# A change to a kernel

A Trainium2 kernel in Tile for eight cores. Each change is traced through the code before it is run; then its result is given, and at the end why.

## The inputs

From the reference program:

~~~python
kernel_name = 'mk_prb_d1_jaxref_r2_a3d7d2'
~~~

The reference program's inputs, by name, type and shape, before any split over the cores:

~~~text
L0_attn_x: bfloat16 [4, 2048, 512]
L0_attn_g: bfloat16 [512]
L0_attn_Wqkv: bfloat16 [512, 1536]
L0_attn_Wo: bfloat16 [512, 512]
L0_ffn_wg: bfloat16 [512, 128]
L0_ffn_we: bfloat16 [128, 512, 512]
~~~

## The kernel

This version passes the check below.

~~~python
import ml_dtypes
import numpy as np
import concourse.bass as bass
import concourse.tile as tile
from concourse import mybir
from concourse.libnrt import ArmIdentity, get_dma_mask_from_physical
F32 = mybir.dt.float32
BF = mybir.dt.bfloat16
F16 = mybir.dt.float16
I32 = mybir.dt.int32
U32 = mybir.dt.uint32
ALU = mybir.AluOpType
ACTF = mybir.ActivationFunctionType
AX = mybir.AxisListType
GROUPS = [list(range(8))]
SCALE = 1.0 / (32.0 ** 0.5)
SHIFT = 20.0
RC = 224
def input_shard_spec():
    return {"L0_ffn_we": (("core_a", "core_b", "hbm"), None, None)}
def _consts():
    i = np.arange(128)
    h = np.zeros((128, 6, 128), np.float16)
    h[:, 0] = i[None, :]
    h[:, 1] = np.eye(128)
    h[:, 2] = i[None, :] > i[:, None]
    h[:, 3] = (i[None, :] > i[:, None]) & (i[None, :] // 8 == i[:, None] // 8)
    h[:, 4] = 1
    h[:, 5] = i[None, :] <= i[:, None]
    ir = np.zeros((16, 8, 32), np.float16)
    for r in range(8):
        ir[:, r, :16] = 1024 * r * np.eye(16)
        ir[:, r, 16:] = RC * r * np.eye(16)
    b = np.concatenate([np.eye(128), np.ones((128, 128))], 1).astype(ml_dtypes.bfloat16)
    tok = (i[:, None] + 128 * np.arange(8)[None, :]).astype(np.float32)
    m = np.repeat((i[None, :] < i[:, None]).astype(np.int8)[:, None, :], 4, 1)
    return h, ir, b, tok, m
def kernel(tc, ins, outs):
    nc = tc.nc
    xf = ins["L0_attn_x"].rearrange("b s d -> (b s) d")
    out = outs[0].rearrange("b s d -> (b s) d")
    g_d, wqkv_d, wo_d = ins["L0_attn_g"], ins["L0_attn_Wqkv"], ins["L0_attn_Wo"]
    wg_d, we_d = ins["L0_ffn_wg"], ins["L0_ffn_we"]
    pid = nc.partition_id()
    with tc.sbuf_pool(name="per", bufs=1) as per, \
         tc.sbuf_pool(name="wk", bufs=3) as wk, \
         tc.tile_pool(name="dr", bufs=1, space=bass.MemoryType.DRAM) as dr, \
         tc.psum_pool(name="psS", bufs=2) as psS, \
         tc.psum_pool(name="psT", bufs=1) as psT, \
         tc.psum_pool(name="psM", bufs=2) as psM, \
         tc.psum_pool(name="psO", bufs=1) as psO:
        def P(shape, dt, name):
            return per.tile(shape, dt, name=name, tag=name)
        wep_cm = tc.sbuf_pool(name="wep", bufs=6)
        wep = wep_cm.__enter__()
        wyb_cm = tc.sbuf_pool(name="wyb", bufs=1)
        wyb = wyb_cm.__enter__()
        ea_cm = tc.sbuf_pool(name="ea", bufs=1)
        ea = ea_cm.__enter__()
        def E(shape, dt, name):
            return ea.tile(shape, dt, name=name, tag=name)
        x9 = P([128, 9, 512], BF, "x9")
        warm = E([1, 1], F32, "warm")
        nc.vector.memset(warm[:], 0.0)
        nc.scalar.activation(out=warm[:], in_=warm[:], func=ACTF.Exp)
        wg = E([128, 4, 129], BF, "wg")
        nc.scalar.dma_start(out=wg[:, :, 0:128], in_=wg_d[:, :].rearrange("(c p) e -> p c e", p=128))
        h_np, ir_np, b_np, tok_np, m_np = _consts()
        cb = P([128, 256], BF, "cb")
        nc.scalar.dma_start(out=cb[:], in_=nc.inline_tensor(b_np, name="const_b")[:, :])
        pidu = P([128, 1], U32, "pidu")
        nc.gpsimd.dma_start(out=pidu[:], in_=nc.partition_id_tensor[:, :].to_broadcast([128, 1]))
        ch = P([128, 6, 128], F16, "ch")
        nc.gpsimd.dma_start(out=ch[:], in_=nc.inline_tensor(h_np, name="const_h")[:, :, :])
        tokL = P([128, 8], F32, "tokL")
        nc.gpsimd.dma_start(out=tokL[:], in_=nc.inline_tensor(tok_np, name="const_tok")[:, :])
        IR = E([16, 8, 32], F16, "IR")
        nc.gpsimd.dma_start(out=IR[:], in_=nc.inline_tensor(ir_np, name="const_ir")[:, :, :])
        msk = P([128, 4, 128], mybir.dt.int8, "msk")
        nc.gpsimd.dma_start(out=msk[:], in_=nc.inline_tensor(m_np, name="const_m")[:, :, :])
        for a, b in ((1, 3), (3, 5), (5, 7), (7, 9)):
            n = (b - a) * 128
            nc.sync.dma_start(
                out=x9[:, a:b, :],
                in_=xf[bass.ds(pid * 1024 + (a - 1) * 128, n), :].rearrange("(t p) d -> p t d", p=128))
        last = nc.sync.dma_start(out=x9[:, 0, :], in_=xf[bass.ds(((pid * 8 + 63) % 64) * 128, 128), :])
        gb = P([128, 4], BF, "gb")
        wqr = E([128, 4, 1536], BF, "wqr")
        wo = P([128, 4, 512], BF, "wo")
        with tc.issue_after(last.ins):
            with nc.allow_non_contiguous_dma(reason="512 gains, once"):
                nc.sync.dma_start(out=gb[:], in_=g_d[:].rearrange("(c p) -> p c", p=128))
            nc.sync.dma_start(out=wqr[:], in_=wqkv_d[:, :].rearrange("(c p) e -> p c e", p=128))
            lastw = nc.sync.dma_start(out=wo[:], in_=wo_d[:, :].rearrange("(c p) e -> p c e", p=128))
        zero = E([128, 512], BF, "zero")
        nc.vector.memset(zero[:], 0.0)
        SBs = [dr.tile([8 * RC, 512], BF, name=f"SB{h}") for h in range(2)]
        wes = []
        with tc.issue_after(lastw.ins):
            def we_load(e):
                we = wep.tile([128, 4, 512], BF, name="we", tag="we")
                with tc.issue_after(lastw.ins):
                    nc.sync.dma_start(out=we[:], in_=we_d[e, :, :].rearrange("(c p) f -> p c f", p=128))
                return we
            for e in range(16):
                wes.append(we_load(e) if e < 6 else (lambda e=e: we_load(e)))
            zfs = [nc.sync.dma_start(out=S[:].rearrange("(p k) d -> p k d", p=128), in_=zero[:].unsqueeze(1).to_broadcast([128, RC // 16, 512]))
                   for S in SBs]
        idb, onesb = cb[:, 0:128], cb[:, 128:256]
        iota, idh, up, bd, ones, lo = (ch[:, k, :] for k in range(6))
        nc.vector.memset(wg[:, :, 128:129], -1.0 / 512.0)
        csum = E([128, 128], F32, "csum")
        pcs = psM.tile([128, 128], F32, name="pcs", tag="mm")
        for c in range(4):
            nc.tensor.matmul(pcs[:], lhsT=onesb, rhs=wg[:, c, 0:128], start=c == 0, stop=c == 3)
        nc.vector.tensor_copy(out=csum[:], in_=pcs[:])
        lg = E([128, 8, 128], F32, "lg")
        mx = E([128, 8, 8], F32, "mx")
        ix = P([128, 8, 8], U32, "ix")
        ixf = P([128, 8, 2], F32, "ixf")
        M = E([128, 8, 2, 128], F16, "M")
        MT = E([128, 8, 2, 128], F16, "MT")
        MV = E([128, 8, 2, 2, 128], F16, "MV")
        negm = P([128, 9], F32, "negm")
        rl = P([128, 8, 2], F32, "rl")
        pcn = psO.tile([1, 256], F32, name="pcn", tag="o")
        xts, pgs = [None] * 8, [None] * 2
        def tr(t):
            pt = psS.tile([128, 4, 128], BF, name="ptx", tag="s", padded_shape=[128, 16, 128])
            for c in range(4):
                nc.tensor.transpose(pt[:, c, :], x9[:, t + 1, c * 128:(c + 1) * 128], idb)
            xts[t] = wk.tile([128, 4, 128], BF, name="xt", tag="xt")
            nc.scalar.copy(out=xts[t][:], in_=pt[:])
        def top(a):
            lps = []
            for t in (a, a + 1):
                lp = psM.tile([128, 129], F32, name="lp", tag="mm")
                for c in range(4):
                    nc.tensor.matmul(lp[:], lhsT=xts[t][:, c, :], rhs=wg[:, c, :], start=c == 0, stop=c == 3)
                lps.append(lp)
            for t in (a, a + 1):
                nc.vector.scalar_tensor_tensor(out=lg[:, t, :], in0=csum[:], scalar=lps[t - a][:, 128:129], in1=lps[t - a][:, 0:128],
                                               op0=ALU.mult, op1=ALU.add)
                nc.vector.tensor_copy(out=negm[:, t + 1:t + 2], in_=lps[t - a][:, 128:129])
            for t in (a, a + 1):
                nc.vector.max(out=mx[:, t, :], in_=lg[:, t, :])
            for t in (a, a + 1):
                nc.vector.max_index(out=ix[:, t, :], in_max=mx[:, t, :], in_values=lg[:, t, :])
            nc.vector.tensor_copy(out=ixf[:, a:a + 2, :], in_=ix[:, a:a + 2, 0:2])
            for t in (a, a + 1):
                for c in range(2):
                    m = nc.vector.tensor_scalar(out=M[:, t, c, :], in0=iota, scalar1=ixf[:, t, c:c + 1], scalar2=None, op0=ALU.is_equal)
                    nc.gpsimd.tensor_scalar(out=MV[:, t, c, 0, :], in0=M[:, t, c, :], scalar1=tokL[:, t:t + 1], scalar2=None, op0=ALU.mult)
            return m
        def count(t):
            nc.tensor.matmul(pcn[:], lhsT=ones[:, 0:1], rhs=M[:, t].rearrange("p c e -> p (c e)"), start=t == 0, stop=t == 7)
        def rank(t):
            pr = psT.tile([128, 256], F32, name="pr", tag="tr")
            for j in range(t + 1):
                nc.tensor.matmul(pr[:], lhsT=up if j == t else ones, rhs=M[:, j].rearrange("p c e -> p (c e)"), start=j == 0, stop=j == t)
            for c in range(2):
                junk = wk.tile([128, 128], F16, name="junk", tag="junk")
                nc.vector.scalar_tensor_tensor(out=junk[:], in0=pr[:, c * 128:(c + 1) * 128], scalar=1.0, in1=M[:, t, c, :],
                                               op0=ALU.mult, op1=ALU.mult, accum_out=rl[:, t, c:c + 1])
        pmts = []
        def mtr(q):
            pm = psS.tile([128, 4, 128], F16, name="pmt", tag="s", padded_shape=[128, 16, 128])
            for k in range(4 * q, 4 * q + 4):
                nc.tensor.transpose(pm[:, k - 4 * q, :], M[:, k // 2, k % 2, :], idh)
            nc.scalar.copy(out=MT[:, 2 * q:2 * q + 2].rearrange("p t c e -> p (t c) e"), in_=pm[:])
        cnt = E([1, 258], F16, "cnt")
        nc.vector.memset(cnt[:, 256:258], 0.0)
        cnta = E([1, 8, 258], F16, "cnta")
        tot = E([1, 16], F32, "tot")
        wlt = E([1, 8, 4], F16, "wlt")
        pidf = P([128, 1], F32, "pidf")
        nc.vector.tensor_copy(out=pidf[:], in_=pidu[:])
        nc.vector.memset(wlt[:], 0.0)
        nc.vector.tensor_scalar(out=wlt[:, :, 0], in0=iota[0:1, 0:8], scalar1=pidf[0:1, :], scalar2=None, op0=ALU.is_lt)
        nc.vector.tensor_scalar(out=wlt[:, :, 3], in0=iota[0:1, 0:8], scalar1=pidf[0:1, :], scalar2=None, op0=ALU.is_lt)
        nc.vector.memset(wlt[:, :, 1], 1.0)
        nco = E([128, 3, 2], F16, "nco")
        nc.vector.memset(nco[:, 2, 0:1], 0.0)
        offs = E([128, 2], F16, "offs")
        pos = P([128, 16], F32, "pos")
        rlv = rl[:].rearrange("p t c -> p (t c)")
        with tc.manual_schedule(engines={mybir.EngineType.PE, mybir.EngineType.DVE}):
            tr(0)
            tr(1)
            for p in range(4):
                if p < 3:
                    tr(2 * p + 2)
                if p:
                    rank(2 * p - 2)
                if p < 3:
                    tr(2 * p + 3)
                lastm = top(2 * p)
                if p:
                    rank(2 * p - 1)
                    count(2 * p - 2)
                    count(2 * p - 1)
                if p > 1:
                    mtr(p - 2)
            count(6)
            count(7)
            lasta = nc.scalar.copy(out=cnt[:, 0:256], in_=pcn[:])
            nc.vector.tensor_reduce(out=tot[:], in_=pcn[:].rearrange("p (k o e) -> p o k e", k=2, o=16), axis=AX.XY, op=ALU.add)
            nc.vector.tensor_reduce(out=cnt[:, 256:257], in_=tot[:], axis=AX.X, op=ALU.max)
            pnc = psM.tile([128, 2], F32, name="pnc", tag="mm")
            for c in range(2):
                for t in range(8):
                    nc.tensor.matmul(pnc[:, c:c + 1], lhsT=M[:, t, c, :], rhs=ones[:, 0:1], start=t == 0, stop=t == 7)
            rank(6)
            mtr(2)
            nc.vector.tensor_copy(out=nco[:, 0, :], in_=pnc[:, 0:1].to_broadcast([128, 2]))
            nc.vector.tensor_copy(out=nco[:, 1, :], in_=pnc[:, 1:2].to_broadcast([128, 2]))
            nc.vector.tensor_copy(out=nco[:, 2, 1:2], in_=pnc[:, 0:1])
            rank(7)
            mtr(3)
            pof = psO.tile([128, 2], F32, name="pof", tag="o")
            nc.tensor.matmul(pof[:], lhsT=bd, rhs=nco[:, 0, :], start=True, stop=False)
            nc.tensor.matmul(pof[:], lhsT=bd, rhs=nco[:, 1, :], start=False, stop=False)
            nc.tensor.matmul(pof[:], lhsT=idh, rhs=nco[:, 2, :], start=False, stop=True)
            nc.vector.tensor_copy(out=offs[:], in_=pof[:])
            plo = psO.tile([128, 16], F32, name="plo", tag="o")
            for k in range(16):
                nc.tensor.matmul(plo[:, k:k + 1], lhsT=MT[:, k // 2, k % 2, :], rhs=offs[:, k % 2:k % 2 + 1], start=True, stop=True)
            nc.vector.scalar_tensor_tensor(out=pos[:], in0=plo[:], scalar=1.0, in1=rlv, op0=ALU.add, op1=ALU.add)
            far = E([128, 16], F32, "far")
            nc.vector.tensor_scalar(out=far[:], in0=pos[:], scalar1=float(RC), scalar2=16384.0, op0=ALU.is_gt, op1=ALU.mult)
            nc.vector.tensor_tensor(out=pos[:], in0=pos[:], in1=far[:], op=ALU.add)
            for k in range(0, 16, 2):
                nc.vector.tensor_scalar(out=MV[:, k // 2, 0, 1, :], in0=M[:, k // 2, 0, :], scalar1=pos[:, k:k + 1], scalar2=None, op0=ALU.mult)
                nc.scalar.activation(out=MV[:, k // 2, 1, 1, :], in_=M[:, k // 2, 1, :], func=ACTF.Copy, scale=pos[:, k + 1:k + 2])
        with tc.collective(replica_groups=GROUPS, shared_outs=[cnta[:]], sems=1) as cc:
            (rs,) = cc.sems
            inc = cc.remote_dma_broadcast_einops(cnta[:], cnt[:], remote_sem=rs, repeat="R p f -> S p R f")
            cc.wait_inc(rs, inc, acquire=[cnta[:]])
        pba = psO.tile([128, 2], F32, name="pba", tag="o")
        for r in range(8):
            nc.tensor.matmul(pba[:], lhsT=cnta[0:1, r, 0:128], rhs=wlt[0:1, r, 0:2], start=r == 0, stop=False)
        for r in range(8):
            nc.tensor.matmul(pba[:], lhsT=cnta[0:1, r, 128:256], rhs=wlt[0:1, r, 2:4], start=False, stop=r == 7)
        basec = E([128, 2], F16, "basec")
        nc.vector.tensor_copy(out=basec[:], in_=pba[:])
        plc = psO.tile([128, 16], F32, name="plc", tag="o")
        for k in range(16):
            nc.tensor.matmul(plc[:, k:k + 1], lhsT=MT[:, k // 2, k % 2, :], rhs=basec[:, k % 2:k % 2 + 1], start=True, stop=True)
        loc = P([128, 16], F32, "loc")
        nc.vector.tensor_tensor(out=loc[:], in0=plc[:], in1=rlv, op=ALU.add)
        pTa = psT.tile([128, 128], F32, name="pTa", tag="tr")
        pTb = psO.tile([128, 128], F32, name="pTb", tag="o")
        for k in range(16):
            oh = wk.tile([128, 128], F16, name="oh", tag="oh")
            nc.vector.tensor_scalar(out=oh[:], in0=iota, scalar1=loc[:, k:k + 1], scalar2=None, op0=ALU.is_equal)
            nc.tensor.matmul(pTa[:], lhsT=MV[:, k // 2, k % 2, 0, :], rhs=oh[:], start=k == 0, stop=k == 15)
            nc.tensor.matmul(pTb[:], lhsT=MV[:, k // 2, k % 2, 1, :], rhs=oh[:], start=k == 0, stop=k == 15)
        tb = E([128, 2, 128], F16, "tb")
        nc.scalar.copy(out=tb[:, 0, :], in_=pTa[:])
        nc.vector.tensor_copy(out=tb[:, 1, :], in_=pTb[:])
        tbr = E([16, 8, 256], F16, "tbr")
        with tc.collective(replica_groups=GROUPS, shared_outs=[tbr[:]], sems=1) as cc:
            (rs,) = cc.sems
            inc = cc.remote_dma_broadcast_einops(tbr[:], tb[:].rearrange("p a s -> p (a s)"), remote_sem=rs,
                                                 rearrange="R (S p) f -> S p R f")
            cc.wait_inc(rs, inc, acquire=[tbr[:]])
        occ = E([16, 8, 128], F16, "occ")
        nc.vector.tensor_scalar(out=occ[:], in0=tbr[:, :, 128:256], scalar1=0.0, scalar2=None, op0=ALU.is_gt)
        pix = psO.tile([128, 32], F32, name="pix", tag="o")
        for r in range(8):
            nc.tensor.matmul(pix[:], lhsT=occ[:, r, :], rhs=IR[:, r, :], start=r == 0, stop=False)
            nc.tensor.matmul(pix[:, 0:16], lhsT=tbr[:, r, 0:128], rhs=idh[0:16, 0:16], start=False, stop=False)
            nc.tensor.matmul(pix[:, 16:32], lhsT=tbr[:, r, 128:256], rhs=idh[0:16, 0:16], start=False, stop=r == 7)
        idx = P([128, 16], I32, "idx")
        nc.vector.tensor_copy(out=idx[:], in_=pix[:, 0:16])
        dix = P([128, 16], I32, "dix")
        nc.vector.tensor_scalar(out=dix[:], in0=pix[:, 16:32], scalar1=-1.0, scalar2=None, op0=ALU.add)
        tmax = E([1, 1], F32, "tmax")
        nc.vector.tensor_reduce(out=tmax[:], in_=cnta[:, :, 256:257].rearrange("p r o -> p (r o)"), axis=AX.X, op=ALU.max)
        fli = P([1, 1], I32, "fli")
        nc.vector.tensor_scalar(out=fli[:], in0=tmax[:], scalar1=float(RC), scalar2=None, op0=ALU.is_gt)
        tmh = E([1, 1], F16, "tmh")
        nc.vector.tensor_scalar(out=tmh[:], in0=tmax[:], scalar1=float(RC), scalar2=None, op0=ALU.is_gt)
        pfl = psO.tile([128, 1], F32, name="pfl", tag="o")
        nc.tensor.matmul(pfl[:], lhsT=ones[0:1, :], rhs=tmh[:], start=True, stop=True)
        flc = P([128, 1], F32, "flc")
        nc.vector.tensor_copy(out=flc[:], in_=pfl[:])
        own = P([128, 8, 2], U32, "own")
        nc.vector.tensor_scalar(out=own[:], in0=ix[:, :, 0:2], scalar1=4, scalar2=None, op0=ALU.logical_shift_right)
        half = P([128, 8, 2], U32, "half")
        nc.vector.tensor_scalar(out=half[:], in0=ix[:, :, 0:2], scalar1=3, scalar2=1, op0=ALU.logical_shift_right, op1=ALU.bitwise_and)
        rif = P([128, 16], F32, "rif")
        nc.vector.tensor_copy(out=rif[:], in_=own[:].rearrange("p t c -> p (t c)"))
        hfl = P([128, 16], F32, "hfl")
        nc.vector.tensor_copy(out=hfl[:], in_=half[:].rearrange("p t c -> p (t c)"))
        nc.vector.scalar_tensor_tensor(out=rif[:], in0=hfl[:], scalar=8.0, in1=rif[:], op0=ALU.mult, op1=ALU.add)
        nc.vector.scalar_tensor_tensor(out=rif[:], in0=rif[:], scalar=float(RC), in1=pos[:], op0=ALU.mult, op1=ALU.add)
        nc.vector.tensor_scalar(out=rif[:], in0=rif[:], scalar1=-1.0, scalar2=float(16 * RC - 1), op0=ALU.add, op1=ALU.min)
        cif = P([128, 16], F32, "cif")
        nc.vector.tensor_scalar(out=cif[:], in0=loc[:], scalar1=127.0, scalar2=float(16 * RC), op0=ALU.min, op1=ALU.add)
        nc.vector.scalar_tensor_tensor(out=cif[:], in0=ixf[:].rearrange("p t c -> p (t c)"), scalar=128.0, in1=cif[:], op0=ALU.mult, op1=ALU.add)
        nc.vector.tensor_tensor(out=cif[:], in0=cif[:], in1=rif[:], op=ALU.subtract)
        ci = P([128, 16], I32, "ci")
        nc.vector.scalar_tensor_tensor(out=ci[:], in0=cif[:], scalar=flc[:], in1=rif[:], op0=ALU.mult, op1=ALU.add)
        def rsq(o, v, eps, n):
            a = wk.tile([128, n], F32, name="rsa", tag="rsa")
            h = wk.tile([128, n], I32, name="rsh", tag="rsh")
            nc.vector.tensor_scalar(out=a[:], in0=v, scalar1=eps, scalar2=None, op0=ALU.add)
            nc.vector.tensor_scalar(out=h[:], in0=a[:].bitcast(I32), scalar1=1, scalar2=None, op0=ALU.arith_shift_right)
            nc.vector.tensor_scalar(out=o.bitcast(I32), in0=h[:], scalar1=-1.0, scalar2=float(0x5f3759df), op0=ALU.mult, op1=ALU.add)
            b = wk.tile([128, n], F32, name="rsb", tag="rsb")
            for _ in range(2):
                nc.vector.scalar_tensor_tensor(out=b[:], in0=o, scalar=-0.5, in1=o, op0=ALU.mult, op1=ALU.mult)
                nc.vector.tensor_tensor(out=b[:], in0=b[:], in1=a[:], op=ALU.mult)
                nc.vector.scalar_tensor_tensor(out=o, in0=b[:], scalar=1.5, in1=o, op0=ALU.add, op1=ALU.mult)
        mv = P([128, 9, 2], F32, "mv")
        rstd = P([128, 9], F32, "rstd")
        nmr = P([128, 9], F32, "nmr")
        ss = P([128, 9], F32, "ss")
        nms = P([128, 9], F32, "nms")
        tmp9 = P([128, 9], F32, "tmp9")
        ssq = P([128, 9], F32, "ssq")
        with tc.issue_after(lasta.ins):
            for i in range(1, 9):
                junk2 = wk.tile([128, 512], BF, name="junk2", tag="junk2", bufs=1)
                nc.scalar.activation(out=junk2[:], in_=x9[:, i, :], func=ACTF.Square, bias=negm[:, i:i + 1], accum_out=ssq[:, i:i + 1])
        with tc.issue_after(lastm.ins):
            st = wk.tile([128, 6], F32, name="st", tag="st")
            nc.vector.bn_stats(out=st[:], in_=x9[:, 0, :])
            nc.vector.bn_aggr(out=mv[:, 0, :], in_=st[:])
        va = mv[:, :, 1]
        nc.vector.tensor_scalar(out=mv[:, 1:9, 1], in0=ssq[:, 1:9], scalar1=1.0 / 512.0, scalar2=None, op0=ALU.mult)
        nc.vector.tensor_scalar(out=negm[:, 0:1], in0=mv[:, 0, 0:1], scalar1=-1.0, scalar2=None, op0=ALU.mult)
        rsq(rstd[:], va, 1e-5, 9)
        nc.vector.tensor_tensor(out=nmr[:], in0=negm[:], in1=rstd[:], op=ALU.mult)
        nc.vector.tensor_tensor(out=tmp9[:], in0=rstd[:], in1=rstd[:], op=ALU.mult)
        nc.vector.tensor_tensor(out=tmp9[:], in0=tmp9[:], in1=va, op=ALU.mult)
        rsq(ss[:], tmp9[:], 1e-6, 9)
        nc.vector.tensor_tensor(out=ss[:], in0=ss[:], in1=rstd[:], op=ALU.mult)
        nc.vector.tensor_tensor(out=nms[:], in0=negm[:], in1=ss[:], op=ALU.mult)
        gs = P([128, 4], F32, "gs")
        nc.vector.tensor_copy(out=gs[:], in_=gb[:])
        wq = P([128, 4, 1536], F16, "wq")
        for c in range(4):
            with tc.issue_after(lasta.ins):
                nc.scalar.activation(out=wq[:, c, :], in_=wqr[:, c, :], func=ACTF.Copy, scale=gs[:, c:c + 1])
        xaT = P([128, 4, 1152], F16, "xaT")
        for n, i in enumerate((1, 2, 3, 4, 5, 6, 7, 8, 0)):
            xa = wk.tile([128, 512], F16, name="xa", tag="xa")
            nc.gpsimd.tensor_scalar(out=xa[:], in0=x9[:, i, :], scalar1=ss[:, i:i + 1], scalar2=nms[:, i:i + 1],
                                    op0=ALU.mult, op1=ALU.add)
            pxa = psS.tile([128, 4, 128], F16, name="pxa", tag="s", padded_shape=[128, 16, 128])
            for c in range(4):
                nc.tensor.transpose(pxa[:, c, :], xa[:, c * 128:(c + 1) * 128], idh)
            nc.scalar.copy(out=xaT[:, :, i * 128:(i + 1) * 128], in_=pxa[:])
        nrv = P([128, 8], F32, "nrv")
        nc.vector.tensor_tensor(out=nrv[:], in0=mx[:, :, 0], in1=rstd[:, 1:9], op=ALU.mult)
        nc.vector.tensor_scalar(out=nrv[:], in0=nrv[:], scalar1=-1.0, scalar2=None, op0=ALU.mult)
        Zg = P([128, 8], F32, "Zg")
        for t in range(8):
            ej = wk.tile([128, 128], F32, name="ej", tag="ej")
            nc.scalar.activation(out=ej[:], in_=lg[:, t, :], func=ACTF.Exp, bias=nrv[:, t:t + 1], scale=rstd[:, t + 1:t + 2],
                                 accum_out=Zg[:, t:t + 1])
        p2 = P([128, 8], F32, "p2")
        nc.vector.tensor_tensor(out=p2[:], in0=mx[:, :, 1], in1=rstd[:, 1:9], op=ALU.mult)
        nc.vector.tensor_tensor(out=p2[:], in0=p2[:], in1=nrv[:], op=ALU.add)
        nc.scalar.activation(out=p2[:], in_=p2[:], func=ACTF.Exp)
        p1 = P([128, 8], F32, "p1")
        nc.vector.reciprocal(out=p1[:], in_=Zg[:])
        nc.vector.tensor_tensor(out=p2[:], in0=p2[:], in1=p1[:], op=ALU.mult)
        den = P([128, 8], F32, "den")
        nc.vector.tensor_tensor(out=den[:], in0=p1[:], in1=p2[:], op=ALU.add)
        nc.vector.tensor_scalar(out=den[:], in0=den[:], scalar1=1.1920928955078125e-07, scalar2=None, op0=ALU.max)
        nc.vector.reciprocal(out=den[:], in_=den[:])
        gw = P([128, 8, 2], F32, "gw")
        nc.vector.tensor_tensor(out=gw[:, :, 0], in0=p1[:], in1=den[:], op=ALU.mult)
        nc.vector.tensor_tensor(out=gw[:, :, 1], in0=p2[:], in1=den[:], op=ALU.mult)
        nc.vector.scalar_tensor_tensor(out=gw[:].rearrange("p t c -> p (t c)"), in0=loc[:], scalar=128.0, in1=gw[:].rearrange("p t c -> p (t c)"),
                                       op0=ALU.is_lt, op1=ALU.mult)
        ea_cm.__exit__(None, None, None)
        GB = dr.tile([16 * RC + 16384, 512], BF, name="GB")
        YB = wyb.tile([128, 16, 512], BF, name="YB", tag="YB")
        scat = []
        e0 = 0
        for n in (2, 2, 4, 4, 4):
            m2 = wk.tile([128, n, 2], F32, name="m2", tag="m2")
            r2 = wk.tile([128, n], F32, name="r2", tag="r2")
            pys = []
            for k in range(n):
                e = e0 + k
                G = wk.tile([128, 512], BF, name="G", tag="G", bufs=4)
                nc.gpsimd.indirect_dma_start(out=G[:], out_offset=None, in_=xf[:, :], in_offset=bass.IndirectOffsetOnAxis(ap=idx[:, e:e + 1], axis=0))
                st = wk.tile([128, 6], F32, name="st", tag="st")
                nc.vector.bn_stats(out=st[:], in_=G[:])
                nc.vector.bn_aggr(out=m2[:, k, :], in_=st[:])
                Xn = wk.tile([128, 512], BF, name="Xn", tag="Xn", bufs=5)
                nc.vector.tensor_scalar(out=Xn[:], in0=G[:], scalar1=m2[:, k, 0:1], scalar2=None, op0=ALU.subtract)
                pys.append(Xn)
            rsq(r2[:], m2[:, :, 1], 1e-5, n)
            for k in range(n):
                e = e0 + k
                we = wes[e]() if callable(wes[e]) else wes[e]
                pt = (psO if e % 2 else psT).tile([128, 4, 128], BF, name="pt", tag="o" if e % 2 else "tr")
                for c in range(4):
                    nc.tensor.transpose(pt[:, c, :], pys[k][:, c * 128:(c + 1) * 128], idb)
                XT = wk.tile([128, 4, 128], BF, name="XT", tag="XT")
                nc.scalar.copy(out=XT[:], in_=pt[:])
                py = psM.tile([128, 512], F32, name="py", tag="mm")
                for c in range(4):
                    nc.tensor.matmul(py[:], lhsT=XT[:, c, :], rhs=we[:, c, :], start=c == 0, stop=c == 3)
                nc.scalar.activation(out=YB[:, e, :], in_=py[:], func=ACTF.Copy, scale=r2[:, k:k + 1])
                sc = nc.gpsimd.indirect_dma_start(out=SBs[e // 8][:, :], out_offset=bass.IndirectOffsetOnAxis(ap=dix[:, e:e + 1], axis=0), in_=YB[:, e, :],
                                                  in_offset=None, bounds_check=8 * RC - 1, oob_is_err=False)
                for o in scat[e // 8 * 8:]:
                    tc.declare_no_dep(sc.ins, o.ins, reason="experts send disjoint rows")
                tc.add_manual_dep(sc.ins, zfs[e // 8].ins.name, mybir.DependencyInfo(mybir.DependencyClass.Sync, mybir.DependencyReason.DATA), reason="zero fill first")
                scat.append(sc)
            e0 += n
            if e0 in (8, 16):
                h = e0 // 8 - 1
                with tc.collective(replica_groups=GROUPS, shared_outs=[GB[:]], sems=1) as cc:
                    (rs,) = cc.sems
                    inc = cc.remote_dma_broadcast_einops(GB[8 * RC * h:8 * RC * (h + 1), :].rearrange("(n r) d -> n (r d)", r=8),
                                                         SBs[h][:].rearrange("(n r) d -> n (r d)", r=8),
                                                         remote_sem=rs, rearrange="R (S i) n -> S (R i) n", exact_deps=True)
                    for o in scat[8 * h:]:
                        tc.add_manual_dep(cc.last_trigger.ins, o.ins.name, mybir.DependencyInfo(mybir.DependencyClass.Sync, mybir.DependencyReason.DATA),
                                          reason="all rows")
                    cc.wait_inc(rs, inc, acquire=[GB[:]])
        over = nc.gpsimd.value_load(fli[0:1, 0:1])
        with tc.If(over > 0):
            with tc.collective(replica_groups=GROUPS, shared_outs=[GB[:]], sems=1) as cc:
                (rs,) = cc.sems
                YD = GB[16 * RC:16 * RC + 16384, :].rearrange("(r e p) f -> r e p f", r=8, e=16)
                inc = 0
                for q in range(4):
                    inc += cc.remote_dma_broadcast_einops(YD[:, 4 * q:4 * q + 4].rearrange("r e p f -> p r e f"), YB[:, 4 * q:4 * q + 4, :],
                                                          remote_sem=rs, repeat="R p e f -> S p R e f", exact_deps=True)
                cc.wait_inc(rs, inc, acquire=[GB[:]])
        wyb_cm.__exit__(None, None, None)
        wep_cm.__exit__(None, None, None)
        par = P([128, 1], F32, "par")
        odd = P([128, 1], U32, "odd")
        nc.vector.tensor_scalar(out=odd[:], in0=pidu[:], scalar1=1, scalar2=None, op0=ALU.bitwise_and)
        nc.vector.tensor_copy(out=par[:], in_=odd[:])
        nc.vector.tensor_scalar(out=par[:], in0=par[:], scalar1=1.0, scalar2=1e30, op0=ALU.subtract, op1=ALU.mult)
        shf = P([128, 1], F32, "shf")
        nc.vector.memset(shf[:], -SHIFT)
        qT = P([128, 4, 1024], BF, "qT")
        kT = P([128, 4, 1152], BF, "kT")
        V = P([128, 9, 16, 33], BF, "V")
        nc.gpsimd.memset(V[:, :, :, 32:33], 1.0)
        def big():
            return psS.tile([128, 512], F32, name="pq", tag="s", padded_shape=[128, 1024])
        for (lo_, hi_) in ((128, 640), (640, 1152), (0, 128)):
            n = hi_ - lo_
            for hg in range(4):
                if lo_:
                    pq = big()
                    for c in range(4):
                        nc.tensor.matmul(pq[:], lhsT=wq[:, c, hg * 128:(hg + 1) * 128], rhs=xaT[:, c, lo_:hi_], start=c == 0, stop=c == 3)
                    nc.scalar.copy(out=qT[:, hg, lo_ - 128:hi_ - 128], in_=pq[:])
                pk = big()
                for c in range(4):
                    nc.tensor.matmul(pk[:, 0:n], lhsT=wq[:, c, 512 + hg * 128:512 + (hg + 1) * 128], rhs=xaT[:, c, lo_:hi_], start=c == 0, stop=c == 3)
                nc.vector.tensor_copy(out=kT[:, hg, lo_:hi_], in_=pk[:, 0:n])
        for i in range(9):
            pv = big()
            for c in range(4):
                nc.tensor.matmul(pv[:], lhsT=xaT[:, c, i * 128:(i + 1) * 128], rhs=wq[:, c, 1024:1536], start=c == 0, stop=c == 3)
            nc.scalar.copy(out=V[:, i, :, 0:32], in_=pv[:].rearrange("p (h d) -> p h d", h=16))
        oA = P([128, 8, 16, 32], BF, "oA")
        Zall = P([128, 16, 8], F32, "Zall")
        def attention(t):
            vd = wk.tile([128, 16, 33], BF, name="vd", tag="vd")
            nc.vector.tensor_tensor(out=vd[:], in0=V[:, t], in1=V[:, t + 1], op=ALU.subtract)
            for u in range(2):
                po = psO.tile([128, 8, 33], F32, name="po", tag="o")
                for w in range(2):
                    sp = psS.tile([128, 2, 2, 2, 128], F32, name="sp", tag="s")
                    for hh in range(2):
                        hg = 2 * u + hh
                        for pc_ in range(2):
                            k0 = (t + pc_) * 128
                            for r in range(2):
                                rr = slice(64 * w + 32 * r, 64 * w + 32 * r + 32)
                                nc.tensor.matmul(sp[:, r, hh, pc_, :], lhsT=kT[rr, hg, k0:k0 + 128], rhs=qT[rr, hg, t * 128:(t + 1) * 128],
                                                 start=True, stop=True)
                    if t == 0:
                        for r in range(2):
                            nc.vector.tensor_scalar(out=sp[:, r, :, 0], in0=sp[:, r, :, 0], scalar1=par[:], scalar2=None, op0=ALU.add)
                    nc.vector.copy_predicated(out=sp[:, :, :, 1, :], mask=msk[:].rearrange("p (r h) q -> p r h q", r=2), data=sp[:, :, :, 0, :])
                    pe = wk.tile([128, 2, 2, 128], BF, name="pe", tag="pe", bufs=4)
                    nc.scalar.activation(out=pe[:], in_=sp[:, :, :, 1, :], func=ACTF.Exp, bias=shf[:], scale=SCALE)
                    pu = wk.tile([128, 2, 2, 128], BF, name="pu", tag="pu", bufs=4)
                    nc.gpsimd.affine_select(out=pu[:].rearrange("p r h q -> p (r h) q"), in_=pe[:].rearrange("p r h q -> p (r h) q"),
                                            pattern=[[0, 4], [-1, 128]], compare_op=ALU.is_gt, fill=0.0, base=0, channel_multiplier=1)
                    for hh in range(2):
                        for r in range(2):
                            h = (2 * u + hh) * 4 + 2 * w + r
                            s = hh * 4 + 2 * w + r
                            nc.tensor.matmul(po[:, s, :], lhsT=pe[:, r, hh, :], rhs=V[:, t + 1, h, :], start=True, stop=False)
                            nc.tensor.matmul(po[:, s, :], lhsT=pu[:, r, hh, :], rhs=vd[:, h, :], start=False, stop=True)
                k = 2 * t + u
                nc.vector.reciprocal(out=Zall[:, k, :], in_=po[:, :, 32])
                nc.vector.tensor_tensor(out=oA[:, t, 8 * u:8 * u + 8, :], in0=po[:, :, 0:32],
                                        in1=Zall[:, k, :].unsqueeze(2).to_broadcast([128, 8, 32]), op=ALU.mult)
        bigp_cm = tc.sbuf_pool(name="bigp", bufs=1)
        bigp = bigp_cm.__enter__()
        bigs = [bigp.tile([128, 8, 2, 512], BF, name=f"big{q}", tag=f"big{q}") for q in range(4)]
        fin = bigp.tile([128, 8, 512], BF, name="fin", tag="fin")
        phys = {ArmIdentity(k, n=128).logical: k for k in range(128)}
        is0 = pid == 0
        def combine(t):
            i = t + 1
            R = wk.tile([128, 512], F32, name="R", tag="R")
            rp = wk.tile([128, 1], F32, name="rp", tag="rp")
            nc.vector.tensor_scalar(out=rp[:], in0=rstd[:, i:i + 1], scalar1=1.0, scalar2=None, op0=ALU.add)
            nc.scalar.activation(out=R[:], in_=x9[:, i, :], func=ACTF.Identity, scale=rp[:], bias=nmr[:, i:i + 1])
            pt = psT.tile([128, 4, 128], BF, name="pt", tag="tr")
            for c in range(4):
                nc.tensor.transpose(pt[:, c, :], oA[:, t].rearrange("p h d -> p (h d)")[:, c * 128:(c + 1) * 128], idb)
            oT = wk.tile([128, 4, 128], BF, name="oT", tag="oT")
            nc.scalar.copy(out=oT[:], in_=pt[:])
            pf = psM.tile([128, 512], F32, name="pf", tag="mm")
            for c in range(4):
                nc.tensor.matmul(pf[:], lhsT=oT[:, c, :], rhs=wo[:, c, :], start=c == 0, stop=False)
            for c in range(2):
                y = bigp.tile([128, 512], BF, name="y", tag="y", bufs=16)
                nc.gpsimd.indirect_dma_start(out=y[:], out_offset=None, in_=GB[:, :], in_offset=bass.IndirectOffsetOnAxis(ap=ci[:, 2 * t + c:2 * t + c + 1], axis=0))
                dg = wk.tile([128, 128], BF, name="dg", tag="dg")
                nc.vector.tensor_scalar(out=dg[:], in0=idb, scalar1=gw[:, t, c:c + 1], scalar2=None, op0=ALU.mult)
                nc.tensor.matmul(pf[:], lhsT=dg[:], rhs=y[:], start=False, stop=c == 1)
            nc.vector.tensor_tensor(out=fin[:, t, :], in0=pf[:], in1=R[:], op=ALU.add)
        for t in range(8):
            attention(t)
            combine(t)
        NG, TG = 4, 2
        with tc.collective(replica_groups=GROUPS, shared_outs=[b[:] for b in bigs], sems=NG) as cc:
            for q in range(NG):
                for arm in tc.SwitchCoreId([mybir.EngineType.Pool], n=128):
                    r = arm.logical % 8
                    dst = phys[arm.logical - r]
                    msk_ = get_dma_mask_from_physical(int(arm), dst)
                    cc.remote_dma(bigs[q][:, r], fin[:, q * TG:(q + 1) * TG, :], remote_sem=cc.sems[q],
                                  pid=ArmIdentity(dst, n=128).pa.pnc, routing_id=arm.pa.rid, dma_engine_mask=msk_)
                    if r == 0:
                        tot = sum(bin(get_dma_mask_from_physical(phys[arm.logical + j], int(arm))).count("1") for j in range(8))
                        cc.wait_inc(cc.sems[q], tot, acquire=[bigs[q][:]])
        for q in range(NG):
            for r in range(8):
                nc.sync.dma_start(out=out[r * 1024 + q * 256:r * 1024 + (q + 1) * 256, :].rearrange("(t p) d -> p t d", p=128), in_=bigs[q][:, r], cond=is0)
        bigp_cm.__exit__(None, None, None)
~~~

## The check

Each version is built for the chip and then run in the instruction-level simulator with its race detector on. The run must end, and the outputs must be finite and agree with the reference within bounds. A version can fail by a data race, a semaphore race, a deadlock, NaN or inf, wrong values, a read of memory that it has not written, or a refusal by the build. The simulator fills memory that was never written with NaN and refuses most reads of bytes that still belong to an earlier tile. Tile gives a tile its slot at its first write; tiles of one tag take their slots in the order in which the code first writes them, while other ready work may be reordered; a deadlock over slots is found when the kernel is built.

## Change 1, to the kernel above

~~~diff
--- before.py
+++ after.py
@@ -16,6 +16,7 @@
 SCALE = 1.0 / (32.0 ** 0.5)
 SHIFT = 20.0
 RC = 224
+ZROW = 16 * RC + 16384
 def input_shard_spec():
     return {"L0_ffn_we": (("core_a", "core_b", "hbm"), None, None)}
 def _consts():
@@ -92,8 +93,6 @@
                 nc.sync.dma_start(out=gb[:], in_=g_d[:].rearrange("(c p) -> p c", p=128))
             nc.sync.dma_start(out=wqr[:], in_=wqkv_d[:, :].rearrange("(c p) e -> p c e", p=128))
             lastw = nc.sync.dma_start(out=wo[:], in_=wo_d[:, :].rearrange("(c p) e -> p c e", p=128))
-        zero = E([128, 512], BF, "zero")
-        nc.vector.memset(zero[:], 0.0)
         SBs = [dr.tile([8 * RC, 512], BF, name=f"SB{h}") for h in range(2)]
         wes = []
         with tc.issue_after(lastw.ins):
@@ -104,8 +103,6 @@
                 return we
             for e in range(16):
                 wes.append(we_load(e) if e < 6 else (lambda e=e: we_load(e)))
-            zfs = [nc.sync.dma_start(out=S[:].rearrange("(p k) d -> p k d", p=128), in_=zero[:].unsqueeze(1).to_broadcast([128, RC // 16, 512]))
-                   for S in SBs]
         idb, onesb = cb[:, 0:128], cb[:, 128:256]
         iota, idh, up, bd, ones, lo = (ch[:, k, :] for k in range(6))
         nc.vector.memset(wg[:, :, 128:129], -1.0 / 512.0)
@@ -122,6 +119,8 @@
         MT = E([128, 8, 2, 128], F16, "MT")
         MV = E([128, 8, 2, 2, 128], F16, "MV")
         negm = P([128, 9], F32, "negm")
+        zrow = P([1, 512], BF, "zrow")
+        nc.vector.memset(zrow[:], 0.0)
         rl = P([128, 8, 2], F32, "rl")
         pcn = psO.tile([1, 256], F32, name="pcn", tag="o")
         xts, pgs = [None] * 8, [None] * 2
@@ -130,7 +129,7 @@
             for c in range(4):
                 nc.tensor.transpose(pt[:, c, :], x9[:, t + 1, c * 128:(c + 1) * 128], idb)
             xts[t] = wk.tile([128, 4, 128], BF, name="xt", tag="xt")
-            nc.scalar.copy(out=xts[t][:], in_=pt[:])
+            xts.append(nc.scalar.copy(out=xts[t][:], in_=pt[:]))
         def top(a):
             lps = []
             for t in (a, a + 1):
@@ -275,33 +274,6 @@
         nc.vector.tensor_copy(out=idx[:], in_=pix[:, 0:16])
         dix = P([128, 16], I32, "dix")
         nc.vector.tensor_scalar(out=dix[:], in0=pix[:, 16:32], scalar1=-1.0, scalar2=None, op0=ALU.add)
-        tmax = E([1, 1], F32, "tmax")
-        nc.vector.tensor_reduce(out=tmax[:], in_=cnta[:, :, 256:257].rearrange("p r o -> p (r o)"), axis=AX.X, op=ALU.max)
-        fli = P([1, 1], I32, "fli")
-        nc.vector.tensor_scalar(out=fli[:], in0=tmax[:], scalar1=float(RC), scalar2=None, op0=ALU.is_gt)
-        tmh = E([1, 1], F16, "tmh")
-        nc.vector.tensor_scalar(out=tmh[:], in0=tmax[:], scalar1=float(RC), scalar2=None, op0=ALU.is_gt)
-        pfl = psO.tile([128, 1], F32, name="pfl", tag="o")
-        nc.tensor.matmul(pfl[:], lhsT=ones[0:1, :], rhs=tmh[:], start=True, stop=True)
-        flc = P([128, 1], F32, "flc")
-        nc.vector.tensor_copy(out=flc[:], in_=pfl[:])
-        own = P([128, 8, 2], U32, "own")
-        nc.vector.tensor_scalar(out=own[:], in0=ix[:, :, 0:2], scalar1=4, scalar2=None, op0=ALU.logical_shift_right)
-        half = P([128, 8, 2], U32, "half")
-        nc.vector.tensor_scalar(out=half[:], in0=ix[:, :, 0:2], scalar1=3, scalar2=1, op0=ALU.logical_shift_right, op1=ALU.bitwise_and)
-        rif = P([128, 16], F32, "rif")
-        nc.vector.tensor_copy(out=rif[:], in_=own[:].rearrange("p t c -> p (t c)"))
-        hfl = P([128, 16], F32, "hfl")
-        nc.vector.tensor_copy(out=hfl[:], in_=half[:].rearrange("p t c -> p (t c)"))
-        nc.vector.scalar_tensor_tensor(out=rif[:], in0=hfl[:], scalar=8.0, in1=rif[:], op0=ALU.mult, op1=ALU.add)
-        nc.vector.scalar_tensor_tensor(out=rif[:], in0=rif[:], scalar=float(RC), in1=pos[:], op0=ALU.mult, op1=ALU.add)
-        nc.vector.tensor_scalar(out=rif[:], in0=rif[:], scalar1=-1.0, scalar2=float(16 * RC - 1), op0=ALU.add, op1=ALU.min)
-        cif = P([128, 16], F32, "cif")
-        nc.vector.tensor_scalar(out=cif[:], in0=loc[:], scalar1=127.0, scalar2=float(16 * RC), op0=ALU.min, op1=ALU.add)
-        nc.vector.scalar_tensor_tensor(out=cif[:], in0=ixf[:].rearrange("p t c -> p (t c)"), scalar=128.0, in1=cif[:], op0=ALU.mult, op1=ALU.add)
-        nc.vector.tensor_tensor(out=cif[:], in0=cif[:], in1=rif[:], op=ALU.subtract)
-        ci = P([128, 16], I32, "ci")
-        nc.vector.scalar_tensor_tensor(out=ci[:], in0=cif[:], scalar=flc[:], in1=rif[:], op0=ALU.mult, op1=ALU.add)
         def rsq(o, v, eps, n):
             a = wk.tile([128, n], F32, name="rsa", tag="rsa")
             h = wk.tile([128, n], I32, name="rsh", tag="rsh")
@@ -320,7 +292,7 @@
         nms = P([128, 9], F32, "nms")
         tmp9 = P([128, 9], F32, "tmp9")
         ssq = P([128, 9], F32, "ssq")
-        with tc.issue_after(lasta.ins):
+        with tc.issue_after(xts[-1].ins):
             for i in range(1, 9):
                 junk2 = wk.tile([128, 512], BF, name="junk2", tag="junk2", bufs=1)
                 nc.scalar.activation(out=junk2[:], in_=x9[:, i, :], func=ACTF.Square, bias=negm[:, i:i + 1], accum_out=ssq[:, i:i + 1])
@@ -347,12 +319,43 @@
         xaT = P([128, 4, 1152], F16, "xaT")
         for n, i in enumerate((1, 2, 3, 4, 5, 6, 7, 8, 0)):
             xa = wk.tile([128, 512], F16, name="xa", tag="xa")
-            nc.gpsimd.tensor_scalar(out=xa[:], in0=x9[:, i, :], scalar1=ss[:, i:i + 1], scalar2=nms[:, i:i + 1],
+            (nc.vector if n < 3 else nc.gpsimd).tensor_scalar(out=xa[:], in0=x9[:, i, :], scalar1=ss[:, i:i + 1], scalar2=nms[:, i:i + 1],
                                     op0=ALU.mult, op1=ALU.add)
             pxa = psS.tile([128, 4, 128], F16, name="pxa", tag="s", padded_shape=[128, 16, 128])
             for c in range(4):
                 nc.tensor.transpose(pxa[:, c, :], xa[:, c * 128:(c + 1) * 128], idh)
             nc.scalar.copy(out=xaT[:, :, i * 128:(i + 1) * 128], in_=pxa[:])
+        tmax = E([1, 1], F32, "tmax")
+        nc.vector.tensor_reduce(out=tmax[:], in_=cnta[:, :, 256:257].rearrange("p r o -> p (r o)"), axis=AX.X, op=ALU.max)
+        fli = P([1, 1], I32, "fli")
+        nc.vector.tensor_scalar(out=fli[:], in0=tmax[:], scalar1=float(RC), scalar2=None, op0=ALU.is_gt)
+        tmh = E([1, 1], F16, "tmh")
+        nc.vector.tensor_scalar(out=tmh[:], in0=tmax[:], scalar1=float(RC), scalar2=None, op0=ALU.is_gt)
+        pfl = psO.tile([128, 1], F32, name="pfl", tag="o")
+        nc.tensor.matmul(pfl[:], lhsT=ones[0:1, :], rhs=tmh[:], start=True, stop=True)
+        flc = P([128, 1], F32, "flc")
+        nc.vector.tensor_copy(out=flc[:], in_=pfl[:])
+        own = P([128, 8, 2], U32, "own")
+        nc.vector.tensor_scalar(out=own[:], in0=ix[:, :, 0:2], scalar1=4, scalar2=None, op0=ALU.logical_shift_right)
+        half = P([128, 8, 2], U32, "half")
+        nc.vector.tensor_scalar(out=half[:], in0=ix[:, :, 0:2], scalar1=3, scalar2=1, op0=ALU.logical_shift_right, op1=ALU.bitwise_and)
+        rif = P([128, 16], F32, "rif")
+        nc.vector.tensor_copy(out=rif[:], in_=own[:].rearrange("p t c -> p (t c)"))
+        hfl = P([128, 16], F32, "hfl")
+        nc.vector.tensor_copy(out=hfl[:], in_=half[:].rearrange("p t c -> p (t c)"))
+        nc.vector.scalar_tensor_tensor(out=rif[:], in0=hfl[:], scalar=8.0, in1=rif[:], op0=ALU.mult, op1=ALU.add)
+        nc.vector.scalar_tensor_tensor(out=rif[:], in0=rif[:], scalar=float(RC), in1=pos[:], op0=ALU.mult, op1=ALU.add)
+        nc.vector.tensor_scalar(out=rif[:], in0=rif[:], scalar1=-1.0, scalar2=float(16 * RC - 1), op0=ALU.add, op1=ALU.min)
+        cif = P([128, 16], F32, "cif")
+        nc.vector.tensor_scalar(out=cif[:], in0=loc[:], scalar1=127.0, scalar2=float(16 * RC), op0=ALU.min, op1=ALU.add)
+        nc.vector.scalar_tensor_tensor(out=cif[:], in0=ixf[:].rearrange("p t c -> p (t c)"), scalar=128.0, in1=cif[:], op0=ALU.mult, op1=ALU.add)
+        nc.vector.tensor_tensor(out=cif[:], in0=cif[:], in1=rif[:], op=ALU.subtract)
+        nc.vector.scalar_tensor_tensor(out=cif[:], in0=cif[:], scalar=flc[:], in1=rif[:], op0=ALU.mult, op1=ALU.add)
+        nc.vector.tensor_scalar(out=hfl[:], in0=loc[:], scalar1=128.0, scalar2=None, op0=ALU.is_ge)
+        nc.vector.tensor_scalar(out=rif[:], in0=cif[:], scalar1=-1.0, scalar2=float(ZROW), op0=ALU.mult, op1=ALU.add)
+        nc.vector.tensor_tensor(out=rif[:], in0=rif[:], in1=hfl[:], op=ALU.mult)
+        ci = P([128, 16], I32, "ci")
+        nc.vector.tensor_tensor(out=ci[:], in0=cif[:], in1=rif[:], op=ALU.add)
         nrv = P([128, 8], F32, "nrv")
         nc.vector.tensor_tensor(out=nrv[:], in0=mx[:, :, 0], in1=rstd[:, 1:9], op=ALU.mult)
         nc.vector.tensor_scalar(out=nrv[:], in0=nrv[:], scalar1=-1.0, scalar2=None, op0=ALU.mult)
@@ -378,7 +381,8 @@
         nc.vector.scalar_tensor_tensor(out=gw[:].rearrange("p t c -> p (t c)"), in0=loc[:], scalar=128.0, in1=gw[:].rearrange("p t c -> p (t c)"),
                                        op0=ALU.is_lt, op1=ALU.mult)
         ea_cm.__exit__(None, None, None)
-        GB = dr.tile([16 * RC + 16384, 512], BF, name="GB")
+        GB = dr.tile([16 * RC + 16384 + 1, 512], BF, name="GB")
+        nc.gpsimd.dma_start(out=GB[ZROW:ZROW + 1, :], in_=zrow[:])
         YB = wyb.tile([128, 16, 512], BF, name="YB", tag="YB")
         scat = []
         e0 = 0
@@ -413,7 +417,6 @@
                                                   in_offset=None, bounds_check=8 * RC - 1, oob_is_err=False)
                 for o in scat[e // 8 * 8:]:
                     tc.declare_no_dep(sc.ins, o.ins, reason="experts send disjoint rows")
-                tc.add_manual_dep(sc.ins, zfs[e // 8].ins.name, mybir.DependencyInfo(mybir.DependencyClass.Sync, mybir.DependencyReason.DATA), reason="zero fill first")
                 scat.append(sc)
             e0 += n
             if e0 in (8, 16):
~~~

### Trace

1. The hunks in order.
   - `ZROW = 16 * RC + 16384` = 19968.
   - `zero` and its memset go; the two `zfs` fills of `SBs[0]`, `SBs[1]` go.
   - `zrow`, [1, 512] BF in `per`, is memset on the Vector engine.
   - `tr` appends its copy instruction to `xts`.
   - The block from `tmax` to `ci` moves below the `xa` loop, with four new lines that redirect `ci`.
   - The Squares issue after `xts[-1].ins` instead of `lasta.ins`.
   - `xa` for n < 3 moves to the Vector engine.
   - `GB` gains one row, filled by a gpsimd DMA from `zrow`.
   - The scatter's manual dependency on `zfs` goes.

2. List handling. `xts = [None] * 8` is indexed 0 to 7; the eight `tr` calls append entries 8 to 15. `xts[t]` in `top` still yields tiles, and `xts[-1]`, read after the schedule block, is the copy instruction of t=7. `pgs` is untouched. Closed.

3. The Squares. Does an early Square read `negm` before it exists? `bias=negm[:, i:i + 1]` for i = 1..8 is written by `tensor_copy(out=negm[:, t + 1:t + 2]` in `top`, earlier in code, so a tracked dependency stands. Could ACT block the manual Tensor/Vector order? Square i=8 needs `top(6)`, which needs the copies of `xt` 6 and 7; the new edge puts those before it on ACT. The remaining ACT work before `top(6)`, the `mtr(0)` copy, depends on transposes whose inputs do not depend on any Square. No cycle exists in the dependencies. `junk2` has one buffer written only by ACT.

4. `xa` on the Vector engine. Input BF, output F16, both in SBUF, with two [128, 1] F32 scalars of equal dtype from `ss` and `nms`: legal under the Vector page's scalar rule. All start at partition 0. `ss` and `nms` are written above in code. The tag `xa` keeps three buffers in the same write order.

5. The moved block. Does anything read its outputs earlier? `fli` is read at `value_load`, `ci` in `combine`, `flc` within the block; all later. Inputs `cnta`, `ix`, `pos`, `loc`, `ixf` are live: the `ea` pool exits only after the `gw` lines, so `tmax` and `tmh` allocate within it. `pfl` on psO tag "o" follows `pix`, whose readers `idx` and `dix` stand above; the `xa` loop uses only psS. The next "o" tile is the expert `pt`. Order intact.

6. Index arithmetic. After the new fma, `cif` = base index. `hfl` is overwritten with (loc >= 128); its earlier use was finished above. `rif` = 19968 - cif, times hfl, and `ci = cif + rif`. With loc=5: ci=cif. With loc=130: ci=19968. All values are integers below 2^24, exact in F32, and converted on the write to I32. GB has 3584 + 16384 + 1 = 19969 rows, so 19968 is the last row and in range. `gw` is zeroed by `loc < 128`, the same boundary, so a dropped token contributes 0 times the zero row.

7. Rows of `SB` never written. The broadcast still sends all 1792 rows of each half, though the scatters write only occupied ones; the rest hold the NaN fill and land in peers' GB. Does a consumer ever gather one? Case no overflow: a token with loc < 128 has its slot in `oh` at its expert, so `tbr` carries its pos, `occ` is 1, and `dix` = pos + 224·r - 1. The receiver of that row computes `rif` = (own + 8·half)·224 + pos - 1. Sender own=2, half=1, pos=1 gives 10·224 = 2240; half 1 of GB begins at 1792 and core 2's chunk at 1792 + 448 = 2240. They match, so the row was scattered. A token with loc >= 128 goes to row 19968. Case overflow: `flc` = 1 selects the dense index 3584 + expert·128 + loc, written by the If block from YB, every row of which comes from the `YB[:, e, :]` activation; dropped tokens again use ZROW. Empty slots have dix = -1 and pos beyond RC carries about 16384, both beyond `bounds_check`, and dropped.

   So NaN bytes are moved by a DMA copy but reach no engine operand. Whether such a transfer alone is objected to is not shown by the printed lines: the stated behaviour is a NaN fill, with refusal only for bytes of an earlier tile. `SB0` and `SB1` are the first tiles of `dr`, and no DRAM pool comes before it, so no earlier tile owned them. This remains the residual doubt.

8. Ordering around SB. With `zfs` gone, who orders scatter against broadcast? `for o in scat[8 * h:]` adds Sync dependencies from `cc.last_trigger` to all eight scatters of the half. Scatters are mutually undeclared, on disjoint rows: (source core, pos) is unique within a half. The removed wait protected only against the removed fill. SB is first written by the scatters, before the broadcast reads it.

9. Ordering around ZROW. The DMA writes `GB[ZROW:ZROW + 1, :]` after the memset of `zrow` (tracked). The later collective names `shared_outs=[GB[:]]` and `acquire=[GB[:]]`, whole-tile accesses that follow the DMA in code and hence wait for it; the gathers read `GB[:, :]` after both. Remote writes cover rows 0 to 3583, and under overflow 3584 to 19967, so none touch 19968. The DMA page's rule, that a dependent DMA needs the completion semaphore of the first, is met by those tracked edges. `YD` still slices exactly 16384 rows.

10. Space. During the early phase `zero` (1024 bytes in `ea`) is exchanged for `zrow` (1024 in `per`): no change. In the late phase `ea` is gone, so 1024 bytes are added. With 32-byte padding: `per` large tiles 69920 (x9, wo, wq, xaT, qT, kT, V, oA) + 2560 (cb, ch, msk) + about 2624 small + 1024 = 76128. `wk` about 44832. `bigp` 65536 + 8192 + 16384 = 90112. Total 211072, against about 208 KiB in the Trainium skill's SBUF page: about 1,800 left. It fits by this count, although the page gives the usable size as approximate.

11. Weighing. No line shows an unordered access, a cycle or a wrong index. The riskiest new access is the broadcast of partly unwritten SB rows; `ci = cif + rif` with ZROW, and `dix` against `rif`, keep those rows out of every gather. The forecast is a pass, with remaining risk in an objection to moving unwritten DRAM and, less, in the narrow space margin.

Verdict before the run: it passes the check (chance of passing: 67 in 100).

### Result

The version produced NaN or inf.

~~~text
concourse.bass_interp.WorkerFailure: Worker process crashed during simulation: 4 (exit code 1), 8 (exit code 1)
Worker 4 raised bass_rust.NonfiniteError: SB0_159 has 52736 nan elements, 45.982142857142854%
(The other workers' errors are in this exception's `raised`, and on stderr.)
~~~

## Trying a fix

Step 7 names the deciding doubt: the broadcast moves `SB` rows that no scatter wrote. The message gives 52736 of 114688 elements of `SB0_159`, that is 103 of the `RC` = 224 rows of 512 for one receiver. Removing `zfs` set it off. The repair must write every row before its scatters, so fill and manual dependency return.

~~~diff
--- before.py
+++ after.py
@@ -94,4 +94,6 @@
             nc.sync.dma_start(out=wqr[:], in_=wqkv_d[:, :].rearrange("(c p) e -> p c e", p=128))
             lastw = nc.sync.dma_start(out=wo[:], in_=wo_d[:, :].rearrange("(c p) e -> p c e", p=128))
+        zero = E([128, 512], BF, "zero")
+        nc.vector.memset(zero[:], 0.0)
         SBs = [dr.tile([8 * RC, 512], BF, name=f"SB{h}") for h in range(2)]
         wes = []
@@ -104,4 +106,6 @@
             for e in range(16):
                 wes.append(we_load(e) if e < 6 else (lambda e=e: we_load(e)))
+            zfs = [nc.sync.dma_start(out=S[:].rearrange("(p k) d -> p k d", p=128), in_=zero[:].unsqueeze(1).to_broadcast([128, RC // 16, 512]))
+                   for S in SBs]
         idb, onesb = cb[:, 0:128], cb[:, 128:256]
         iota, idh, up, bd, ones, lo = (ch[:, k, :] for k in range(6))
@@ -418,4 +422,5 @@
                 for o in scat[e // 8 * 8:]:
                     tc.declare_no_dep(sc.ins, o.ins, reason="experts send disjoint rows")
+                tc.add_manual_dep(sc.ins, zfs[e // 8].ins.name, mybir.DependencyInfo(mybir.DependencyClass.Sync, mybir.DependencyReason.DATA), reason="zero fill first")
                 scat.append(sc)
             e0 += n
~~~

The fills write all 1792 rows of both `SBs`, and each scatter waits for its fill, so the broadcasts read only written rows. The early phase gains 1024 bytes beside `zrow`: about 209760 against about 208 KiB, below the late phase's 211072, which already built. `ZROW`, the redirected `ci`, the Squares and the Vector `xa` stay. The remaining risk is a fault in the late gathers that the stop at `SB0` hid; the recounted indices make it small. Chance of passing: 88 in 100.

The patched version passed the check.

The run confirms that the filled `SBs` pass the check; the patched version was not run on a chip. The patch cures the unwritten read. It gives up one aim of the change, dropping the fill, while `zrow`, the `ci` redirect, the Squares and the Vector `xa` stay. With the fill back, the redirect is no longer needed: without it a dropped token would gather a zero or a written row, which `gw` multiplies by 0. "must write every row before its scatters" is too strong: each row must be written before the send, though a whole-buffer fill must precede the scatters.

## Why change 1 failed

The deciding rule comes from the message: the bf16 rows that a broadcast like this one sends are checked for non-finite data, even when no engine uses them. Before the change, the `zfs` fills wrote all of both `SBs`, and the manual dependency put each scatter after its fill, so the padding rows sent by the broadcast held zeros. Since `ci` names only scattered rows, rows of the dense exchange or `ZROW`, the padding is never gathered.

On a chip the stale padding rows would be copied and never read, so only the checker objects.

The trace in hindsight. Step 7 reached the deciding place, and its sentence "So NaN bytes are moved by a DMA copy but reach no engine operand" is true. What failed is the next one: "Whether such a transfer alone is objected to is not shown by the printed lines". The check's text lists "NaN or inf" and "a read of memory that it has not written" as failures, and the broadcast is such a read. That was printed. For the same reason its clause "with refusal only for bytes of an earlier tile" is false. The step's index arithmetic (2240 in the example, `ZROW` for dropped tokens) holds.

Step 8 holds on this: the removed wait did order the scatters only against the removed fill. It treats ordering alone and does not ask which rows that fill had defined.

Step 11 named this broadcast as the riskiest access, and kept an objection to it as a remaining risk, but rested its forecast on `dix`, `rif` and `ZROW`, which protect the gathers and not the send. The sums in step 10 (69920, 44832, 211072) recount correctly.

To carry over. When a change removes the fill of a buffer that is later sent whole, list every row that the send reads and its writer; keeping the unwritten rows out of later gathers does not cover the send itself.
